# A change to a kernel

A Trainium2 kernel in Tile for eight cores. Each change is traced through the code before it is run; then its result is given, and at the end why.

## The inputs

From the reference program:

~~~python
kernel_name = 'mk_conv_preact_d2_conv_nchw96_cb91d3'
~~~

The reference program's inputs, by name, type and shape, before any split over the cores:

~~~text
x: bfloat16 [8, 96, 256, 256]
L0_conv_w_qkv: bfloat16 [288, 96]
L0_conv_w_proj: bfloat16 [96, 96]
L0_conv_gamma: bfloat16 [96]
L0_conv_beta: bfloat16 [96]
L1_conv_base_w: bfloat16 [96, 1, 5, 5]
L1_conv_base_b: bfloat16 [96]
L1_conv_base_scale: bfloat16 [1, 96, 1, 1]
L1_conv_wconv_w: bfloat16 [3, 384, 1, 5, 5]
L1_conv_wscale: bfloat16 [3, 1, 384, 1, 1]
~~~

## The kernel

This version passes the check below. Parts that the changes do not touch are left out, as marked.

~~~python
from contextlib import ExitStack
import numpy as np
import ml_dtypes
from concourse import mybir
import concourse.bass as bass
import concourse.tile as tile
BF = mybir.dt.bfloat16
F32 = mybir.dt.float32
A = mybir.AluOpType
AF = mybir.ActivationFunctionType
# ... lines 11 to 27 stand in the diff
    eye = np.eye(128)
    perm = np.zeros((96, 96))
    for h in range(8):
        for m in range(12):
            perm[h * 12 + m, m * 8 + h] = 1.0
    mask = np.zeros((96, 104))
    for c in range(96):
        for j in range(96):
            mask[c, j] = 1.0 if c // 12 == j % 8 else 0.0
        mask[c, 96 + c // 12] = 1.0
    hm = np.zeros((96, 8))
    for j in range(96):
        hm[j, j % 8] = 1.0
    cb = np.zeros((128, 128 + 96 + 104 + 8))
    cb[:, 0:128] = eye
    cb[:96, 128:224] = perm
    cb[:96, 224:328] = mask
    cb[:96, 328:336] = hm
    gm = np.zeros((96, 192), np.float32)
    for c in range(96):
        for d in range(96):
            gm[c, d] = 1.0 if c // 3 == d // 3 else 0.0
        gm[c, 96 + c] = 1.0
    return _bf(cb), gm
def dr(nc, a, name):
    return nc.inline_tensor(a, name=name)
def phase_a(tc, ins, xr, yr, st128, E, cst, wargs):
    from concourse.kernels.custom_comms.mesh import tile_mesh_allgather_device, tile_mesh_alltoall_device
    nc = tc.nc
    cb, gm = cst
    st_sb = st128[0:96, :]
    I128 = cb[:, 0:128]
    I96 = cb[0:96, 0:96]
    perm = cb[0:96, 128:224]
    mask = cb[0:96, 224:328]
# ... lines 63 to 71 stand in the diff
        with tc.sbuf_pool(name="wt", bufs=1) as wp:
            wq = wp.tile([96, 3, 96], BF, name="wq")
            nc.sync.dma_start(out=wq[:], in_=ins["L0_conv_w_qkv"][:, :].rearrange("(t o) c -> o t c", t=3))
            wpj = wp.tile([96, 96], BF, name="wpj")
            nc.sync.dma_start(out=wpj[:], in_=ins["L0_conv_w_proj"][:, :])
            WT32 = wp.tile([96, 288], F32, name="WT32")
            WpT = wp.tile([96, 96], BF, name="WpT")
            Wqk = wp.tile([97, 192], BF, name="Wqk")
            Wv = wp.tile([97, 96], BF, name="Wv")
            WqN = wp.tile([96, 97], BF, name="WqN")
            g32 = wp.tile([96, 193], F32, name="g32")
            with tc.psum_pool(name="p1w", bufs=1) as pw, tc.psum_pool(name="p1", bufs=4) as pp, \
                    tc.psum_pool(name="p1g", bufs=1) as pg, tc.sbuf_pool(name="s1", bufs=2) as s1, \
                    tc.psum_pool(name="p1b", bufs=2) as pb, tc.sbuf_pool(name="s1w", bufs=1) as s1w:
                pwt = pw.tile([96, 384], F32, name="pwt")
                for t in range(3):
                    nc.tensor.matmul(pwt[:, t * 96:t * 96 + 96], wq[:, t, :], perm if t < 2 else I96, start=True, stop=True)
                nc.tensor.matmul(pwt[:, 288:384], wpj[:], I96, start=True, stop=True)
                nc.vector.tensor_copy(WT32[:], pwt[:, 0:288])
                nc.vector.tensor_copy(WpT[:], pwt[:, 288:384])
                gram = pg.tile([128, 97], F32, name="gram")
                xins, xbt = {}, {}
                def load(wy):
                    if wy < 16:
                        xins[wy] = s1.tile([96, 4096], BF, name="xin")
                        nc.sync.dma_start(out=xins[wy][:], in_=x[0, :, 16 * wy:16 * wy + 16, :].rearrange("c r w -> c (r w)"))
                def reblock(wy):
                    if wy < 16:
                        xbt[wy] = s1.tile([96, 4096], BF, name="xb1")
                        nc.vector.tensor_copy(
                            xbt[wy][:].rearrange("c (X r w) -> c X r w", X=16, r=16),
                            xins.pop(wy)[:].rearrange("c (r X w) -> c X r w", X=16, r=16))
                        nc.scalar.dma_start(out=xs[:, wy, :], in_=xbt[wy][:])
                def transp(wy, i0):
                    for f in range(2):
                        pt = pp.tile([128, 4, 128], F32, name="pt")
                        for i in range(4):
                            n = i0 + 4 * f + i
                            nc.tensor.matmul(pt[:, i, 0:96], xbt[wy][:, n * 128:(n + 1) * 128], I96, start=True, stop=True)
                        dst = XT[i0 // 8][:, 0:96, :].rearrange("p c (i j) -> p i c j", j=16)[:, 4 * f:4 * f + 4, :, wy]
                        if (i0 // 4 + f) % 8 in (0, 1, 3, 4, 6):
                            nc.scalar.activation(dst, pt[:, :, 0:96], AF.Copy)
                        else:
                            nc.vector.tensor_copy(dst, pt[:, :, 0:96])
                def grams(wy, i0):
                    q = i0 // 8
                    for i in range(8):
                        idx = i * 16 + wy
                        nc.tensor.matmul(gram[:], XT[q][:, 0:128, idx], XT[q][:, 0:97, idx],
# ... lines 121 to 127 stand in the diff
                    for i0 in range(0, 32, 8):
                        transp(wy, i0)
# ... lines 130 to 135 stand in the diff
                        for k in range(8):
                            wb.step(wy // 8, 8 * (wy % 4) + k)
                while pend:
                    grams(*pend.pop(0))
                nc.vector.tensor_copy(g32[:, 0:97], gram[0:96, :])
                tmp = wp.tile([96, 96], F32, name="tmpd")
                nc.vector.tensor_tensor(tmp[:], g32[:, 0:96], gm[:, 96:192], A.mult)
                nc.vector.tensor_reduce(st_sb[:, 4:5], tmp[:], AX.X, A.add)
                nc.vector.tensor_copy(st_sb[:, 3:4], g32[:, 96:97])
                pgs = pw.tile([96, 2], F32, name="pwt")
                nc.tensor.matmul(pgs[:], gm[:, 0:96], st_sb[:, 3:5], start=True, stop=True)
                mv = wp.tile([96, 4], F32, name="mv")
                nc.vector.tensor_scalar(mv[:, 0:2], pgs[:], 1.0 / (3 * NPIX), None, A.mult)
                rstd, u = group_stats(nc, wp, mv[:, 0:1], mv[:, 1:2], "a")
                L = wp.tile([96, 97], F32, name="Lm")
                nc.vector.tensor_scalar(L[:, 0:96], gm[:, 96:192], rstd, None, A.mult)
                nc.vector.tensor_copy(L[:, 96:97], u)
                pa = pw.tile([97, 288], F32, name="pwt")
                nc.tensor.matmul(pa[:], L[:], WT32[:], start=True, stop=True)
                nc.vector.tensor_copy(Wqk[:], pa[:, 0:192])
                nc.vector.tensor_copy(Wv[:], pa[:, 192:288])
                pn = pw.tile([96, 97], F32, name="pwt")
                nc.tensor.matmul(pn[:], WT32[:, 0:96], L[:], start=True, stop=True)
                nc.vector.tensor_copy(WqN[:], pn[:])
            with tc.psum_pool(name="p2k", bufs=2) as pk, tc.psum_pool(name="p2g", bufs=1) as pg, \
                    tc.psum_pool(name="p2w", bufs=5) as pw, tc.sbuf_pool(name="s2", bufs=2) as s2, \
                    tc.sbuf_pool(name="s2b", bufs=1) as s2b, tc.sbuf_pool(name="s2q", bufs=5) as s4, \
# ... lines 163 to 173 stand in the diff
                NB = 2
                Ks = [s2b.tile([128, 8, 104], BF, name=f"Kb{i}") for i in range(NB)]
                for t in Ks:
                    nc.gpsimd.memset(t[:, :, 96:104], 1.0)
                gy = pg.tile([128, 193], F32, name="gy")
                G = {}
                groups = [(X, k) for X in range(16) for k in range(4)]
                NG = len(groups)
                def blk(gi, b):
                    return xbs[gi % NX][:, b * 128:(b + 1) * 128]
                def ldx(gi):
                    if gi < NG:
                        X, k = groups[gi]
                        nc.sync.dma_start(out=xbs[gi % NX][0:96, :].rearrange("c (w f) -> c w f", w=4),
                                          in_=xs[:, 4 * k:4 * k + 4, X * 256:X * 256 + 256])
                def sE(gi, h):
# ... lines 190 to 192 left out
                    for hf in range(2 * h, 2 * h + 2):
                        pq = pk.tile([128, 2, 192], F32, name="pq")
                        for b in range(2):
                            nc.tensor.matmul(pq[:, b, :], blk(gi, hf * 2 + b), Wqk[:], start=True, stop=True)
                        nc.scalar.activation(qk[:, 2 * hf:2 * hf + 2, :], pq[:], AF.Copy)
                def sSQ(gi):
# ... lines 199 to 201 left out
                    nc.vector.tensor_tensor(SQ[:], qf, qf, A.mult)
                def sTree(gi):
                    d = G[gi]
                    SQ = d["SQ"]
                    nc.gpsimd.tensor_tensor(SQ[:, :, 0:48], SQ[:, :, 0:48], SQ[:, :, 48:96], A.add)
                    nc.gpsimd.tensor_tensor(SQ[:, :, 0:24], SQ[:, :, 0:24], SQ[:, :, 24:48], A.add)
                    N2 = d["N2"] = s2.tile([128, 16, 8], F32, name="N2")
                    nc.gpsimd.tensor_tensor(N2[:], SQ[:, :, 0:8], SQ[:, :, 8:16], A.add)
                    nc.gpsimd.tensor_tensor(N2[:], N2[:], SQ[:, :, 16:24], A.add)
# ... lines 211 to 214 left out
                def sRK(gi):
# ... lines 216 to 218 left out
                    nc.scalar.activation(rk[:], LN[:, :, 1, :], AF.Exp, scale=-0.5)
                    nq = d["nq"] = s4.tile([128, 8, 8], F32, name="nq")
                    nc.scalar.activation(nq[:], LN[:, :, 0, :], AF.Exp, scale=0.5)
                def sK(gi):
# ... lines 223 to 225 left out
                    nc.vector.tensor_tensor(
                        K[:, :, 0:96].rearrange("p b (m h) -> p b m h", h=8),
                        d["qk"][:, :, 96:192].rearrange("p b (m h) -> p b m h", h=8),
                        rk[:].unsqueeze(2).broadcast_to([128, 8, 12, 8]), A.mult)
                def sB(gi):
# ... lines 231 to 233 left out
                    pG = pw.tile([128, 4, 104], F32, name="w")
                    for w in range(4):
                        for g in range(2):
                            idx = (2 * (X % 4) + g) * 16 + 4 * k + w
                            nc.tensor.matmul(pG[:, w, :], XT[X // 4][:, 0:128, idx], K[:, 2 * w + g, :], start=(g == 0), stop=(g == 1))
                    Gs = d["Gs"] = s2.tile([97, 416], BF, name="Gs")
                    nc.scalar.activation(Gs[:], pG[0:97].rearrange("p w f -> p (w f)"), AF.Copy)
                def sD1(gi):
                    d = G[gi]
                    pS = pw.tile([96, 4], F32, name="w")
                    pKV = pw.tile([96, 4, 104], F32, name="w")
# ... lines 245 to 248 left out
                    nc.vector.tensor_tensor(KVT[:], pKV[:], mask.unsqueeze(1).broadcast_to([96, 4, 104]), A.mult)
                    KS = d["KS"] = s2.tile([96, 4, 8], BF, name="KS")
                    nc.vector.scalar_tensor_tensor(KS[:], pS[:].unsqueeze(2).broadcast_to([96, 4, 8]), 1e-6,
                                                   hm.unsqueeze(1).broadcast_to([96, 4, 8]), A.add, A.mult)
                def sD2(gi):
                    d = G[gi]
                    pM = pw.tile([104, 4, 96], F32, name="w")
                    for w in range(4):
                        nc.tensor.matmul(pM[:, w, :], d["KVT"][:, w, :], WpT[:], start=True, stop=True)
                    pW = pw.tile([97, 32], F32, name="w")
# ... lines 259 to 263 left out
                def sF1(gi):
                    d = G[gi]
                    pD = pw.tile([128, 8, 8], F32, name="w")
# ... lines 267 to 269 left out
                    nc.vector.scalar_tensor_tensor(Dn[:], d["nq"][:], 256.0, pD[:], A.mult, A.add)
                def sF2(gi):
# ... lines 272 to 275 left out
                    nc.scalar.activation(rD[:], Dn[:], AF.Exp, scale=-1.0)
                def sQ(gi):
# ... lines 278 to 280 left out
                    nc.vector.tensor_tensor(
                        QS[:, :, 0:96].rearrange("p b (m h) -> p b m h", h=8),
                        d["qk"][:, :, 0:96].rearrange("p b (m h) -> p b m h", h=8),
                        rD[:].unsqueeze(2).broadcast_to([128, 8, 12, 8]), A.mult)
                def sQ2(gi):
                    d = G[gi]
                    nc.gpsimd.tensor_tensor(d["QS"][:, :, 96:104], d["nq"][:], d["rD"][:], A.mult)
                def sA(gi):
                    d = G[gi]
                    QTS = d["QTS"] = s2.tile([104, 8, 128], BF, name="QTS")
                    pT = pw.tile([104, 8, 128], BF, name="w")
# ... lines 292 to 294 left out
                def sC(gi):
                    d = G[gi]
                    X, k = groups[gi]
                    ydst = YT[X // 4][:, 0:96, :].rearrange("p c (g j) -> p j g c", j=16)
                    for hf in range(2):
                        pY = pw.tile([128, 4, 96], F32, name="w")
# ... lines 301 to 303 left out
                        nc.scalar.activation(ydst[:, j0:j0 + 2, g0:g0 + 2, :], pY[:].rearrange("p (w g) c -> p w g c", g=2), AF.Copy)
                def sZ(gi):
                    del G[gi]
                    X, k = groups[gi]
                    yt = YT[X // 4]
                    last4 = X % 4 == 3 and k == 3
                    for b in range(8):
                        w, g = b // 2, b % 2
                        idx = (2 * (X % 4) + g) * 16 + 4 * k + w
                        first = gi == 0 and b == 0
                        last = gi == NG - 1 and b == 7
                        nc.tensor.matmul(gy[:, 0:96], yt[:, :, idx], yt[:, 0:96, idx], start=first, stop=False)
                        nc.tensor.matmul(gy[:, 96:193], yt[:, :, idx], XT[X // 4][:, 0:97, idx], start=False, stop=last)
# ... lines 317 to 323 stand in the diff
                        f(gi)
                ldx(0), ldx(1)
                for t in range(NG + 6):
                    ldx(t + 2)
                    with tc.manual_schedule(engines={mybir.EngineType.PE, mybir.EngineType.Activation, mybir.EngineType.DVE}):
                        go(sSQ, t - 1)
                        go(lambda g: sE(g, 0), t)
                        go(sB, t - 3)
                        go(sA, t - 5)
                        go(sLN, t - 2)
                        go(lambda g: sE(g, 1), t)
                        go(sRK, t - 2)
                        go(sF1, t - 4)
                        go(sD1, t - 3)
                        go(sF2, t - 4)
                        go(sK, t - 2)
                        go(sQ, t - 4)
                        go(sZ, t - 6)
                        go(sC, t - 5)
                        go(sD2, t - 3)
                        go(sTree, t - 1)
# ... lines 345 to 351 stand in the diff
                nc.vector.tensor_reduce(st_sb[:, 1:2], tmp[:], AX.X, A.add)
# ... lines 353 to 360 stand in the diff
    o = pool.tile([96, 2, n], F32, name="gs_o" + nm)
    nc.vector.tensor_tensor(v[:, 0, :], mean, mean, A.mult)
    nc.vector.tensor_tensor(v[:, 1, :], msq, v[:, 0, :], A.subtract)
    nc.vector.tensor_scalar(v[:, 1, :], v[:, 1, :], 0.0, 1e-5, A.max, A.add)
    nc.scalar.activation(v[:, 1, :], v[:, 1, :], AF.Ln)
    nc.scalar.activation(o[:, 0, :], v[:, 1, :], AF.Exp, scale=-0.5)
    nc.vector.scalar_tensor_tensor(o[:, 1, :], mean, -1.0, o[:, 0, :], A.mult, A.mult)
    return o[:, 0, :], o[:, 1, :]
def const_b():
    T = np.zeros((125, 46 + 512), np.float32)
    Ar, Bc = T[:, :46].reshape(125, 2, 23), T[:, 46:].reshape(125, 16, 2, 16)
    for py in range(2):
        for ri in range(23):
# ... lines 374 to 381 left out
    for mx in range(16):
        for tx in range(2):
            for kx in range(16):
                sx, px = kx + 16 * tx - mx, mx % 2
                dx, sg = (sx + px) // 2, (-1) ** (px + (sx + px) % 2)
                for dy in range(5):
                    if 0 <= dx < 5:
                        for s in range(4):
                            Bc[s * 25 + dy * 5 + dx, mx, tx, kx] = sg if s % 2 else 1
                    if 0 <= sx - 2 < 5:
                        Bc[100 + dy * 5 + sx - 2, mx, tx, kx] = 1.0
# ... lines 393 to 400 left out
                        U[ys[a] * 16 + xs[b], a * 3 + b, oy * 16 + ox] = 0.5
    P = np.zeros((128, 4, 128), np.float32)
    R = np.zeros((128, 2, 2, 64), np.float32)
    for ky in range(8):
        for kx in range(16):
            k = ky * 16 + kx
            for dy in range(2):
                for dx in range(2):
                    P[k, dy * 2 + dx, (4 * dy + ky // 2) * 16 + 8 * dx + kx // 2] = 0.5
            if kx >= 4:
                R[k, ky // 4, 0, (ky % 4) * 16 + kx - 4] = 1.0
            else:
                R[k, ky // 4, 1, (ky % 4) * 16 + kx + 12] = 1.0
# ... lines 414 to 439 stand in the diff
        F = self.F = self.p.tile([125, 16, 2, 368], BF, name="F")
        A_ = self.T[:, 0:46].unsqueeze(1).unsqueeze(3).broadcast_to([125, 8, 46, 16])
        B_ = self.T[:, 46:558].rearrange("p (m t k) -> p m t k", m=16, t=2)
# ... lines 443 to 458 stand in the diff
        else:
            nc.vector.tensor_copy(dst, src)
        if k == 31:
            nc.scalar.dma_start(out=self.WD[:, tx], in_=self.WT[:])
def stats(tc, ins, E, gm, parx, pid, bcast):
    nc = tc.nc
    with tc.sbuf_pool(name="stp", bufs=1, reuse_waits="tile") as p, tc.psum_pool(name="stq", bufs=1, reuse_waits="tile") as pq:
        gb = p.tile([96, 2], BF, name="gb")
        nc.sync.dma_start(out=gb[:, 0:1], in_=ins["L0_conv_gamma"][:].unsqueeze(1))
        nc.sync.dma_start(out=gb[:, 1:2], in_=ins["L0_conv_beta"][:].unsqueeze(1))
        e = p.tile([96, 5, 8], F32, name="e")
        nc.vector.tensor_scalar(e[:], E[0:96, :, 0:5].rearrange("p b f -> p f b"), 1.0 / NPIX, None, A.mult)
        t = p.tile([96, 2], F32, name="tt")
        nc.vector.tensor_reduce(t[:], e[:, 0:2, :], AX.X, A.add)
        nc.vector.tensor_scalar(t[:], t[:], 0.125, None, A.mult)
        rs, u = group_stats(nc, p, t[:, 0:1], t[:, 1:2], "b")
        par = p.tile([96, 18], F32, name="par")
        a, bb = par[:, 0:1], par[:, 1:2]
        nc.vector.tensor_tensor(a, rs, gb[:, 0:1], A.mult)
        nc.vector.scalar_tensor_tensor(bb, u, gb[:, 0:1], gb[:, 1:2], A.mult, A.add)
        s12 = p.tile([96, 2, 8], F32, name="s12")
        w = p.tile([96, 2, 8], F32, name="w")
        sy, syy, syx, sx, sxx = (e[:, i, :] for i in range(5))
        nc.vector.scalar_tensor_tensor(w[:, 0, :], sy, a, sx, A.mult, A.add)
        nc.vector.tensor_scalar(s12[:, 0, :], w[:, 0, :], bb, None, A.add)
        nc.vector.scalar_tensor_tensor(w[:, 0, :], w[:, 0, :], 2.0, bb.broadcast_to([96, 8]), A.mult, A.add)
        nc.vector.scalar_tensor_tensor(w[:, 0, :], w[:, 0, :], bb, sxx, A.mult, A.add)
        nc.vector.tensor_scalar(w[:, 1, :], syy, a, None, A.mult)
        nc.vector.scalar_tensor_tensor(w[:, 1, :], syx, 2.0, w[:, 1, :], A.mult, A.add)
        nc.vector.scalar_tensor_tensor(s12[:, 1, :], w[:, 1, :], a, w[:, 0, :], A.mult, A.add)
        pg = pq.tile([96, 16], F32, name="pg2")
        nc.tensor.matmul(pg[:], gm[:, 0:96], s12[:].rearrange("p a b -> p (a b)"), start=True, stop=True)
        mv = p.tile([96, 16], F32, name="mv2")
        nc.vector.tensor_scalar(mv[:], pg[:], 1.0 / 3, None, A.mult)
# ... lines 493 to 533 stand in the diff
            for q in range(4):
                nc.vector.tensor_tensor(x2v[:, :, 8 * q:8 * q + 8, :], t[:, :, q, :].rearrange("p b (i j) -> p b i j", j=16),
                                        xt[:, :, q, cc, :].rearrange("p b (i j) -> p b i j", j=16), A.add)
# ... lines 537 to 545 stand in the diff
            Zv = ch[c]["Zv"]
            nc.vector.tensor_copy(E1[:, :, :, 1:16], Zv[:, :, 1].rearrange("p X (b j) -> p X b j", b=8)[:, :, :, 0:15])
            nc.vector.tensor_copy(S0[:, :, :, 0:15], Zv[:, :, 0].rearrange("p X (b j) -> p X b j", b=8)[:, :, :, 1:16])
        def low(c):
            d = ch[c]
            Zv = d["Zv"]
            W = lambda lev, ty, tx: Ws[c][:, tx, lev, ty, :]
            for h in range(2):
                p1 = pq.tile([128, 4, 8, 16], F32, name="sm")
                for k in range(4):
                    dy, dx = k // 2, k % 2
                    rhs = Zv.rearrange("p (A x) g f -> p A x g f", x=2)[:, 4 * h:4 * h + 4, dx, dy, :]
                    nc.tensor.matmul(p1[:].rearrange("p a b j -> p a (b j)"), P(dy, dx), rhs, start=(k == 0), stop=(k == 3))
                nc.scalar.activation(T1[:, 1 + 4 * h:5 + 4 * h, :, 1:17], p1[:], AF.Copy)
            yield
            p2 = pq.tile([128, 4, 8, 8], F32, name="sm")
            for k in range(4):
                dy, dx = k // 2, k % 2
                rhs = T1[:, 1:9, :, 1:17].rearrange("p (A x) b (j y) -> p A x b j y", x=2, y=2)[:, :, dx, :, :, dy]
                nc.tensor.matmul(p2[:], P(dy, dx), rhs, start=(k == 0), stop=(k == 3))
            nc.scalar.activation(T2[:, 1:5, :, 1:9], p2[:], AF.Copy)
            C1 = d["C1"] = sb.tile([128, 2, 9, 128], BF, name="C1")
            C2 = sb.tile([128, 5, 8, 9], BF, name="C2")
            pcs = []
            for a0 in range(0, 9, 3):
                pc = pq.tile([128, 3, 8, 17], F32, name="sm")
                pcs.append(pc)
                for k in range(4):
                    ty, tx = k // 2, k % 2
                    nc.tensor.matmul(pc[:], W(1, ty, tx), T1[:, a0 + tx:a0 + tx + 3, :, ty:ty + 17], start=(k == 0), stop=False)
                if a0 == 3:
                    p3 = pq.tile([128, 5, 8, 9], F32, name="sm")
                    for k in range(4):
                        ty, tx = k // 2, k % 2
                        nc.tensor.matmul(p3[:], W(2, ty, tx), T2[:, tx:tx + 5, :, ty:ty + 9], start=(k == 0), stop=(k == 3))
# ... lines 581 to 596 left out
        def outp(c, g, h, ob):
            d = ch[c]
            Zv, xg = d["Zv"], d["xg"]
            W = lambda ty, tx: Ws[c][:, tx, 0, ty, :]
            flat = lambda t: t.rearrange("p b j -> p (b j)")
            ps = pp.tile([128, 8, 8, 16], F32, name="ps")
            for part in range(2):
                for s in range(8):
                    X = 8 * h + s
                    todo = []
                    def add(lhsT, rhs, lo, hi, y0, y1):
                        todo.append((lhsT, rhs.rearrange("k (y x) -> k y x", x=16)[:, :, lo:hi], ps[:, s, y0:y1, lo:hi]))
                    if part == 0:
                        for tx in range(2):
                            Xt = X + tx
                            lo, hi = 8 * tx, 16
                            rlo, rhi = (0, 12) if tx == 0 else (12, 16)
                            if X == 15:
                                lo, hi, Xt = (0, 12, 15) if tx == 0 else (12, 16, 0)
                            z0, z1 = Zv[:, Xt, 0, :], Zv[:, Xt, 1, :]
                            if g == 0:
                                add(z0, W(0, tx), lo, hi, 0, 8)
                                add(z1, W(1, tx), lo, hi, 0, 8)
                                add(xg[:, Xt, 0, :], R(1, tx), rlo, rhi, 0, 4)
                                add(xg[:, Xt, 1, :], R(0, tx), rlo, rhi, 4, 8)
                            else:
                                add(z0, W(1, tx)[:, 64:128], lo, hi, 0, 4)
                                add(flat(E1[:, Xt]), W(0, tx)[:, 64:128], lo, hi, 0, 4)
                                add(z1, W(0, tx)[:, 0:64], lo, hi, 4, 8)
                                add(flat(S0[:, Xt]), W(1, tx)[:, 0:64], lo, hi, 4, 8)
                                add(xg[:, Xt, 0, :], R(0, tx), rlo, rhi, 0, 4)
                                add(xg[:, Xt, 1, :], R(1, tx), rlo, rhi, 4, 8)
                    else:
# ... lines 630 to 633 left out
                            xs_ = [(O, (X + 1) // 2, 0, 16)]
                        else:
                            xs_ = [(L, X // 2, 0, 4), (H, X // 2 + 1, 4, 16)]
                        for xc, X1, lo, hi in xs_:
                            if g == 0:
                                add(C1[:, 0, X1, :], U(L, xc)[:, 0:64], lo, hi, 0, 4)
                                add(C1[:, 1, X1, :], U(H, xc)[:, 64:128], lo, hi, 4, 8)
                            else:
                                add(C1[:, 0, X1, :], U(O, xc)[:, 64:128], lo, hi, 0, 4)
                                add(C1[:, 1, X1, :], U(O, xc)[:, 0:64], lo, hi, 4, 8)
                    for n, (l, r, o) in enumerate(todo):
                        nc.tensor.matmul(o, l, r, start=(part == 0 and n == 0 and s % 4 == 0), stop=(part == 1 and n == len(todo) - 1 and s % 4 == 3))
                if part == 0:
# ... lines 647 to 672 stand in the diff
                loadw(c + 1)
                next(lw)
                next(oa)
                next(lw)
                next(ob_)
# ... lines 678 to 694 stand in the diff
def pick_engines(src, dst, rank, n):
    from concourse.libnrt import get_dma_mask_from_physical
    m = get_dma_mask_from_physical(src, dst)
    e = [i for i in range(16) if m >> i & 1]
    k = (rank * n) % len(e)
    return sum(1 << i for i in (e + e)[k:k + n])
def send_root(tc, ld, src, stream, NE=4):
    from concourse.libnrt import PhysicalAddress, logical_to_physical_core_id
    with tc.collective(replica_groups=ALL8, shared_outs=[ld[:]], sems=1, stream=stream, alternate_barrier_sems=True) as cc:
        for arm in tc.SwitchCoreId([mybir.EngineType.Pool], n=256):
            rank = arm.logical % 8
            root = logical_to_physical_core_id(arm.logical - rank, arm.node_id_4, trn_type="TRN2")
            if rank:
                cc.remote_dma(ld[:, rank - 1, :], src, remote_sem=cc.sems[0], pid=PhysicalAddress.from_phys(root).pnc,
                              routing_id=arm.pa.rid, dma_engine_mask=pick_engines(arm.pa.phys, root, rank, NE))
            else:
                cc.wait_entry_barrier(synchronizes=[ld[:]])
                cc.wait_inc(cc.sems[0], 7 * NE, acquire=[ld[:]])
def kernel(tc, ins, outs):
    nc = tc.nc
    cbn, gmn = const_a()
    Fn, cb2n = const_b()
    nc.scalar.preload_act_table_set("natural_log_exp_and_others")
    pid = nc.sync.partition_id()
    DR = bass.MemoryType.DRAM
    with tc.sbuf_pool(name="cst", bufs=1) as cp, tc.tile_pool(name="xch", bufs=1, space=DR) as xd:
        cb = cp.tile([128, 336], BF, name="cb")
        nc.sync.dma_start(out=cb[:], in_=dr(nc, cbn, "c_cb")[:, :])
        gm = cp.tile([96, 192], F32, name="gmt")
        nc.sync.dma_start(out=gm[:], in_=dr(nc, gmn, "c_gm")[:, :])
# ... lines 725 to 758 stand in the diff
~~~

## The check

Each version is built for the chip and then run in the instruction-level simulator with its race detector on. The run must end, and the outputs must be finite and agree with the reference within bounds. A version can fail by a data race, a semaphore race, a deadlock, NaN or inf, wrong values, a read of memory that it has not written, or a refusal by the build. The simulator fills memory that was never written with NaN and refuses most reads of bytes that still belong to an earlier tile. Tile gives a tile its slot at its first write; tiles of one tag take their slots in the order in which the code first writes them, while other ready work may be reordered; a deadlock over slots is found when the kernel is built. The race detector takes semaphore waits and drains, with what follows from them, as order. Queue order serves between TensorE's matmuls and transposes, except in the row-tile case below; on another engine it does not order a compute instruction's write after an earlier compute instruction's read, whatever the distance. It also counts as data races, when nothing orders them, two engines on one PSUM bank and 32-partition quadrant, reads included; two matmuls from different row tiles of one tiling mode into one bank and quadrant; and two Pool instructions in which different Q7 cores both read or both write the same 16 partitions, the cores being counted from each operand's start partition. A wait on an engine's compute instruction covers its earlier compute instructions. Most reads of SBUF or PSUM bytes last written under another tensor's name are refused, padding included.

## Change 1, to the kernel above

~~~diff
--- before.py
+++ after.py
@@ -11,17 +11,13 @@
 AX = mybir.AxisListType
 ALL8 = [list(range(8))]
 NPIX = 65536
-NL = 3
+NL = 4
+NC = 13
+SLOTS = list(range(8, NC)) + list(range(8))
+PAIRS = [(8, 2), (10, 2), (12, 1), (0, 2), (2, 2), (4, 2), (6, 2)]
 def input_shard_spec():
     s = ("core_a", "core_b", "hbm")
-    return {
-        "x": (s, None, None, None),
-        "L1_conv_base_w": (s, None, None, None),
-        "L1_conv_base_b": (s,),
-        "L1_conv_base_scale": (None, s, None, None),
-        "L1_conv_wconv_w": (None, s, None, None, None),
-        "L1_conv_wscale": (None, None, s, None, None),
-    }
+    return {"x": (s, None, None, None)}
 def _bf(a):
     return np.ascontiguousarray(a, dtype=np.float32).astype(ml_dtypes.bfloat16)
 def const_a():
@@ -63,9 +59,11 @@
     hm = cb[0:96, 328:336]
     x = ins["x"]
     with tc.sbuf_pool(name="slots", bufs=1) as sp, tc.tile_pool(name="xsd", bufs=1, space=bass.MemoryType.DRAM) as dp:
-        XB = sp.tile([128, 4 * 97 + 31, 128], BF, name="xbig")
-        XT = [XB[:, 97 * q:97 * q + 128, :] for q in range(4)]
-        nc.gpsimd.memset(XB[:, 388:419, :], 0.0)
+        XB = sp.tile([128, 8 + 4 * 97 + 31, 128], BF, name="xbig")
+        XT = [XB[:, 8 + 97 * q:136 + 97 * q, :] for q in range(4)]
+        XS = [XB[:, 97 * q:97 * q + 8 * NC, :] for q in range(4)]
+        nc.gpsimd.memset(XB[:, 0:8, :], 0.0)
+        nc.gpsimd.memset(XB[:, 396:427, :], 0.0)
         for q in range(4):
             nc.gpsimd.memset(XT[q][:, 96, :], 1.0)
         xs = dp.tile([96, 16, 4096], BF, name="xs")
@@ -121,7 +119,6 @@
                                          start=(wy == 0 and i0 + i == 0), stop=(wy == 15 and i0 + i == 31))
                 load(0), load(1), reblock(0)
                 pend = []
-                wb = Weights(tc, ins, *wargs, s1w, pb, pw)
                 for wy in range(16):
                     load(wy + 2)
                     reblock(wy + 1)
@@ -130,6 +127,8 @@
                         pend.append((wy, i0))
                         if len(pend) > 2:
                             grams(*pend.pop(0))
+                    if wy == 0:
+                        wb = Weights(tc, *wargs, s1w, pb, pw)
                     if wy in (0, 8):
                         wb.table(wy // 8)
                     if wy % 8 >= 4:
@@ -163,11 +162,13 @@
                     tc.sbuf_pool(name="s2p", bufs=1) as s1p, tc.sbuf_pool(name="s2m", bufs=3) as s3:
                 NX = 7
                 xbs = [s2b.tile([97, 1024], BF, name=f"xb2_{i}") for i in range(NX)]
-                YB = s2b.tile([128, 128, 128], BF, name="ybig")
-                YT = [YB[:]] + XT[:3]
+                YB = s2b.tile([128, 136, 128], BF, name="ybig")
+                YT = [YB[:, 8:136, :]] + XT[:3]
+                YS = [YB[:, 0:8 * NC, :]] + XS[:3]
                 for t in xbs:
                     nc.gpsimd.memset(t[96:97, :], 1.0)
-                nc.gpsimd.memset(YB[:, 96:128, :], 0.0)
+                nc.gpsimd.memset(YB[:, 0:8, :], 0.0)
+                nc.gpsimd.memset(YB[:, 104:136, :], 0.0)
                 sel = s2b.tile([97, 1], BF, name="sel")
                 nc.gpsimd.memset(sel[:], 0.0)
                 nc.gpsimd.memset(sel[96:97, :], 1.0)
@@ -317,7 +318,7 @@
                     if last4 and gi < NG - 1:
                         send_y(X // 4)
                 def send_y(q):
-                    tile_mesh_alltoall_device(tc, yr[q][:], YT[q][:, 0:96, :].rearrange("p (s c) i -> p s (c i)", s=8),
+                    tile_mesh_alltoall_device(tc, yr[q][:], YS[q].rearrange("p (s c) i -> p s (c i)", s=8),
                                               replica_groups=ALL8, stream="x")
                 def go(f, gi):
                     if 0 <= gi < NG:
@@ -345,7 +346,7 @@
                         go(sQ2, t - 4)
                     if t % 8 == 7 and t < 32:
                         q = t // 8
-                        tile_mesh_alltoall_device(tc, xr[q][:], XT[q][:, 0:96, :].rearrange("p (s c) i -> p s (c i)", s=8),
+                        tile_mesh_alltoall_device(tc, xr[q][:], XS[q].rearrange("p (s c) i -> p s (c i)", s=8),
                                                   replica_groups=ALL8, stream="x")
                 nc.vector.tensor_copy(g32[:], gy[0:96, :])
                 nc.vector.tensor_tensor(tmp[:], g32[:, 0:96], gm[:, 96:192], A.mult)
@@ -353,8 +354,9 @@
                 nc.vector.tensor_copy(st_sb[:, 0:1], g32[:, 192:193])
                 nc.vector.tensor_tensor(tmp[:], g32[:, 96:192], gm[:, 96:192], A.mult)
                 nc.vector.tensor_reduce(st_sb[:, 2:3], tmp[:], AX.X, A.add)
-                tile_mesh_allgather_device(tc, E[:], st128[:], "R P F -> S P R F", replica_groups=ALL8, stream="e")
-                send_y(3)
+                with tc.manual_schedule(engines={mybir.EngineType.Pool}):
+                    tile_mesh_allgather_device(tc, E[:], st128[:], "R P F -> S P R F", replica_groups=ALL8, stream="e")
+                    send_y(3)
 def group_stats(nc, pool, mean, msq, nm):
     n = mean.shape[-1]
     v = pool.tile([96, 2, n], F32, name="gs_v" + nm)
@@ -414,26 +416,30 @@
     cb = np.concatenate([U.reshape(128, -1), P.reshape(128, -1), R.reshape(128, -1)], 1)
     return _bf(T), _bf(cb)
 class Weights:
-    def __init__(self, tc, ins, WD, cb, Td, p, pp, pq):
+    def __init__(self, tc, WD, cb, Td, wsrc, pid, p, pp, pq):
         nc = self.nc = tc.nc
         self.p, self.pp, self.WD, self.n = p, pp, WD, 0
-        w36 = p.tile([36, 4, 25], BF, name="w36")
-        s36 = p.tile([36, 4], BF, name="s36")
-        bw = p.tile([12, 25], BF, name="bw")
-        bs = p.tile([12, 1], BF, name="bs")
+        N = 3 * NC
+        w = p.tile([N, 4, 25], BF, name="w39")
+        sc = p.tile([N, 4], BF, name="s39")
+        bw = p.tile([NC, 25], BF, name="bw")
+        bs = p.tile([NC, 1], BF, name="bs")
         self.T = p.tile([125, 558], BF, name="Ttab")
+        wcP, scP, bwP, bsP = wsrc
+        own = bass.ds(pid * NC, NC)
         nc.scalar.dma_start(out=self.T[:], in_=Td[:, :])
-        nc.scalar.dma_start(out=w36[:], in_=ins["L1_conv_wconv_w"][:, :, 0, :, :].rearrange("l (c s) y x -> (l c) s (y x)", s=4))
-        nc.scalar.dma_start(out=s36[:], in_=ins["L1_conv_wscale"][:, 0, :, 0, 0].rearrange("l (c s) -> (l c) s", s=4))
-        nc.scalar.dma_start(out=bw[:], in_=ins["L1_conv_base_w"][:, 0, :, :].rearrange("c y x -> c (y x)"))
-        nc.scalar.dma_start(out=bs[:], in_=ins["L1_conv_base_scale"][0, :, 0, 0].unsqueeze(1))
-        W = p.tile([36, 125], BF, name="W36")
+        for l in range(3):
+            nc.sync.dma_start(out=w[l * NC:(l + 1) * NC].rearrange("c s t -> c (s t)"), in_=wcP[l, own, :])
+            nc.sync.dma_start(out=sc[l * NC:(l + 1) * NC], in_=scP[l, own, :])
+        nc.sync.dma_start(out=bw[:], in_=bwP[own, :])
+        nc.sync.dma_start(out=bs[:], in_=bsP[own, :])
+        W = p.tile([N, 125], BF, name="W39")
         nc.gpsimd.memset(W[:], 0.0)
-        nc.gpsimd.tensor_tensor(W[:, 0:100].rearrange("p (s t) -> p s t", s=4), w36[:], s36[:].unsqueeze(2).broadcast_to([36, 4, 25]), A.mult)
-        nc.gpsimd.tensor_tensor(W[0:12, 100:125], bw[:], bs[:].broadcast_to([12, 25]), A.mult)
-        pt = pq.tile([125, 36], F32, name="pwt")
-        nc.tensor.matmul(pt[:], W[:], cb[0:36, 0:36], start=True, stop=True)
-        self.WR = p.tile([125, 36], BF, name="WR")
+        nc.gpsimd.tensor_tensor(W[:, 0:100].rearrange("p (s t) -> p s t", s=4), w[:], sc[:].unsqueeze(2).broadcast_to([N, 4, 25]), A.mult)
+        nc.gpsimd.tensor_tensor(W[0:NC, 100:125], bw[:], bs[:].broadcast_to([NC, 25]), A.mult)
+        pt = pq.tile([125, N], F32, name="pwt")
+        nc.tensor.matmul(pt[:], W[:], cb[0:N, 0:N], start=True, stop=True)
+        self.WR = p.tile([125, N], BF, name="WR")
         nc.vector.tensor_copy(self.WR[:], pt[:])
     def table(self, tx):
         nc = self.nc
@@ -443,16 +449,16 @@
         Fv = F[:].rearrange("p m a (r k) -> p m (a r) k", k=16)
         for h in range(2):
             nc.gpsimd.tensor_tensor(Fv[:, 8 * h:8 * h + 8], A_, B_[:, 8 * h:8 * h + 8, tx, :].unsqueeze(2).broadcast_to([125, 8, 46, 16]), A.mult)
-        self.WT = self.p.tile([128, 12, 3, 2, 128], BF, name="WT")
+        self.WT = self.p.tile([128, NC, 3, 2, 128], BF, name="WT")
     def step(self, tx, k):
         nc = self.nc
         ty, my, h = k // 16, k // 2 % 8, k % 2
         pw = self.pp.tile([128, 8, 64], F32, name="pwb")
         o = (8 * ty - my + 7) * 16
         for mx in range(8):
-            nc.tensor.matmul(pw[:, mx, 0:36], self.F[:, 8 * h + mx, my % 2, o:o + 128], self.WR[:], start=True, stop=True)
+            nc.tensor.matmul(pw[:, mx, 0:3 * NC], self.F[:, 8 * h + mx, my % 2, o:o + 128], self.WR[:], start=True, stop=True)
         dst = self.WT[:, :, :, ty, my * 16 + h * 8:my * 16 + h * 8 + 8].rearrange("p c l m -> p l c m")
-        src = pw[:, :, 0:36].rearrange("p m (l c) -> p l c m", c=12)
+        src = pw[:, :, 0:3 * NC].rearrange("p m (l c) -> p l c m", c=NC)
         self.n += 1
         if self.n % 2:
             nc.scalar.activation(dst, src, AF.Copy)
@@ -493,41 +499,49 @@
         r2, n2 = group_stats(nc, p, mv[:, 0:8], mv[:, 8:16], "c")
         nc.vector.tensor_copy(par[:, 2:10], r2)
         nc.vector.tensor_copy(par[:, 10:18], n2)
-        nc.sync.dma_start(out=parx[:], in_=par[:])
-        nc.sync.dma_start(out=bcast[:], in_=parx[bass.ds(pid * 12, 12), :].rearrange("c f -> (c f)").partition_broadcast(128))
-def phase_b(tc, ins, xr, yr, WD, cb, par, bias, emit, stats_):
+        nc.sync.dma_start(out=parx[8:104], in_=par[:])
+        nc.sync.dma_start(out=bcast[:], in_=parx[bass.ds(pid * NC, NC), :].rearrange("c f -> (c f)").partition_broadcast(128))
+def phase_b(tc, ins, xr, yr, WD, cb, par_, bias, emit, stats_):
     nc = tc.nc
     U = lambda a, b: cb[:, (a * 3 + b) * 128:(a * 3 + b + 1) * 128]
     P = lambda dy, dx: cb[:, 1152 + (dy * 2 + dx) * 128:1152 + (dy * 2 + dx + 1) * 128]
     R = lambda h, tx: cb[:, 1664 + (2 * h + tx) * 64:1664 + (2 * h + tx) * 64 + 64]
     O, L, H = 0, 1, 2
     with tc.sbuf_pool(name="bs", bufs=1, reuse_waits="tile") as sb, tc.sbuf_pool(name="bw", bufs=2, reuse_waits="tile") as sw, \
-            tc.sbuf_pool(name="bo", bufs=3, reuse_waits="tile") as so, tc.sbuf_pool(name="bx", bufs=2, reuse_waits="tile") as sx, \
+            tc.sbuf_pool(name="bo", bufs=3, reuse_waits="tile") as so, \
             ExitStack() as ctx:
         T1 = sb.tile([128, 10, 8, 18], BF, name="T1")
         T2 = sb.tile([128, 6, 8, 10], BF, name="T2")
         E1 = sb.tile([128, 16, 8, 16], BF, name="E1")
         S0 = sb.tile([128, 16, 8, 16], BF, name="S0")
         ch, io, Ws = {}, {}, {}
-        def load(p):
-            if p < 6:
-                for a in "xy":
-                    io[a, p] = sx.tile([128, 8, 4, 2, 128], BF, name=a + "t")
+        pid_a = nc.scalar.partition_id()
+        xts = [sb.tile([128, 8, 4, 2, 128], BF, name="xt")]
+        yts = [sb.tile([128, 8, 4, 2, 128], BF, name=f"yt{i}") for i in range(2)]
+        wcs = [sb.tile([128, 2, 3, 2, 128], BF, name=f"Wc{i}") for i in range(2)]
+        def load(a, p):
+            if p < 7:
+                c0, n = PAIRS[p]
+                kw = {"cond": pid_a > 0} if p > 2 else {}
+                t = io[a, p] = xts[0] if a == "x" else yts[p % 2]
                 for q in range(4):
-                    for a, r in (("x", xr), ("y", yr)):
-                        nc.scalar.dma_start(out=io[a, p][:, :, q].rearrange("p b c i -> p b (c i)"), in_=r[q][:, :, p * 256:(p + 1) * 256])
-        def loadw(c):
-            if c < 12:
-                Ws[c] = sw.tile([128, 2, 3, 2, 128], BF, name="Wc")
-                nc.scalar.dma_start(out=Ws[c][:], in_=WD[:, :, c])
+                    src = (xr if a == "x" else yr)[q][:, :, c0 * 128:(c0 + n) * 128]
+                    nc.scalar.dma_start(out=t[:, :, q, 0:n].rearrange("p b c i -> p b (c i)"), in_=src, **kw)
+        def loadw(li):
+            if li < NC:
+                Ws[li] = wcs[li % 2]
+                kw = {"cond": pid_a > 0} if li > 4 else {}
+                nc.scalar.dma_start(out=Ws[li][:], in_=WD[:, :, SLOTS[li]], **kw)
         def prep(c):
-            if c >= 12:
+            if c >= NC:
                 return
-            d, cc = ch.setdefault(c, {}), c % 2
-            xt, yt = io["x", c // 2], io["y", c // 2]
+            d = ch.setdefault(c, {})
+            p, cc = (c // 2, c % 2) if c < 5 else ((c + 1) // 2, (c + 1) % 2)
+            xt, yt = io["x", p], io["y", p]
+            par = par_[:, SLOTS[c]:SLOTS[c] + 1, :]
             t = yt[:, :, :, cc, :]
-            nc.vector.tensor_scalar(t[:, 0:5], t[:, 0:5], par[:, c, 0:1], par[:, c, 1:2], A.mult, A.add)
-            nc.scalar.activation(t[:, 5:8], t[:, 5:8], AF.Identity, scale=par[:, c, 0:1], bias=par[:, c, 1:2])
+            nc.vector.tensor_scalar(t[:, 0:5], t[:, 0:5], par[:, 0, 0:1], par[:, 0, 1:2], A.mult, A.add)
+            nc.scalar.activation(t[:, 5:8], t[:, 5:8], AF.Identity, scale=par[:, 0, 0:1], bias=par[:, 0, 1:2])
             x2 = d["x2"] = sw.tile([128, 32, 128], BF, name="x2")
             Z = d["Z"] = sw.tile([128, 32, 128], BF, name="Z")
             x2v = x2[:].rearrange("p i (b j) -> p b i j", b=8)
@@ -537,9 +551,9 @@
             for b in range(8):
                 zb, xb = Z[:, :, b * 16:b * 16 + 16], x2[:, :, b * 16:b * 16 + 16]
                 if b % 3 == 1:
-                    nc.scalar.activation(zb, xb, AF.Identity, scale=par[:, c, 2 + b:3 + b], bias=par[:, c, 10 + b:11 + b])
+                    nc.scalar.activation(zb, xb, AF.Identity, scale=par[:, 0, 2 + b:3 + b], bias=par[:, 0, 10 + b:11 + b])
                 else:
-                    nc.vector.tensor_scalar(zb, xb, par[:, c, 2 + b:3 + b], par[:, c, 10 + b:11 + b], A.mult, A.add)
+                    nc.vector.tensor_scalar(zb, xb, par[:, 0, 2 + b:3 + b], par[:, 0, 10 + b:11 + b], A.mult, A.add)
             d["Zv"] = Z[:].rearrange("p (X g) f -> p X g f", g=2)
             d["xg"] = x2[:].rearrange("p (X g) f -> p X g f", g=2)
         def shifted(c):
@@ -647,26 +661,25 @@
                     yield
             ns = 8 if h == 0 else 7
             dst = ob[:, :, 4 + 128 * h:4 + 128 * h + 16 * ns].rearrange("p y (s x) -> p s y x", x=16)
-            nc.scalar.activation(dst, ps[:, 0:ns], AF.Identity, bias=bias[:, c:c + 1])
+            nc.scalar.activation(dst, ps[:, 0:ns], AF.Identity, bias=bias[:, SLOTS[c]:SLOTS[c] + 1])
             if h == 1:
-                nc.vector.tensor_scalar(ob[:, :, 244:256], ps[:, 7, :, 0:12], bias[:, c:c + 1], None, A.add)
-                nc.vector.tensor_scalar(ob[:, :, 0:4], ps[:, 7, :, 12:16], bias[:, c:c + 1], None, A.add)
+                nc.vector.tensor_scalar(ob[:, :, 244:256], ps[:, 7, :, 0:12], bias[:, SLOTS[c]:SLOTS[c] + 1], None, A.add)
+                nc.vector.tensor_scalar(ob[:, :, 0:4], ps[:, 7, :, 12:16], bias[:, SLOTS[c]:SLOTS[c] + 1], None, A.add)
             yield
         for t in (T1, T2):
             nc.vector.memset(t[:], 0.0)
         nc.vector.memset(E1[:, :, :, 0], 0.0)
         nc.vector.memset(S0[:, :, :, 15], 0.0)
-        load(0)
+        load("x", 0)
+        load("y", 0)
         loadw(0)
         stats_()
-        load(1)
         pp = ctx.enter_context(tc.psum_pool(name="bp", bufs=2, reuse_waits="tile"))
         pq = ctx.enter_context(tc.psum_pool(name="bq", bufs=4, reuse_waits="tile"))
-        order = {mybir.EngineType.PE, mybir.EngineType.Activation, mybir.EngineType.DVE}
-        with tc.manual_schedule(engines=order):
+        with tc.manual_schedule(engines={mybir.EngineType.PE, mybir.EngineType.Activation, mybir.EngineType.DVE}):
             prep(0)
-        for c in range(12):
-            with tc.manual_schedule(engines=order):
+            load("y", 1)
+            for c in range(NC):
                 obs = [so.tile([128, 8, 256], BF, name="ob") for _ in range(2)]
                 lw = low(c)
                 oa, ob_ = outp(c, 0, 0, obs[0]), outp(c, 0, 1, obs[0])
@@ -678,17 +691,20 @@
                 next(lw)
                 next(oa)
                 next(ob_)
-            emit(c, 0, obs[0])
-            with tc.manual_schedule(engines=order):
+                emit(c, 0, obs[0])
                 shifted(c)
                 prep(c + 1)
-                if c % 2 == 0 and c:
-                    load(c // 2 + 1)
                 for h in range(2):
                     o = outp(c, 1, h, obs[1])
                     next(o)
                     next(o)
-            emit(c, 1, obs[1])
+                emit(c, 1, obs[1])
+                if c + 1 in (1, 3, 4, 6, 8, 10):
+                    p = (c + 1) // 2 + 1 if c + 1 < 4 else (c + 2) // 2 + 1
+                    if c + 1 == 4:
+                        p = 3
+                    load("x", p)
+                    load("y", p + 1)
 def store_rows(eng, dst, g, h, src, **kw):
     f = 1024 * (1 + h) if g == 0 else 3072 * h
     eng.dma_start(out=dst.rearrange("b (j y) x -> b j (y x)", j=16)[:, :, f:f + 1024], in_=src, **kw)
@@ -725,34 +741,45 @@
         st128 = cp.tile([128, 8], F32, name="st")
         nc.gpsimd.memset(st128[:], 0.0)
         E = cp.tile([128, 8, 8], F32, name="E")
-        bcast = cp.tile([128, 12, 18], F32, name="bcast")
-        bias16 = cp.tile([128, 12], BF, name="bias16")
-        nc.sync.dma_start(out=bias16[:], in_=ins["L1_conv_base_b"][:].partition_broadcast(128))
-        bias = cp.tile([128, 12], F32, name="bias")
+        bcast = cp.tile([128, NC, 18], F32, name="bcast")
+        bias16 = cp.tile([128, NC], BF, name="bias16")
+        bias = cp.tile([128, NC], F32, name="bias")
+        wcP = xd.tile([3, 104, 100], BF, name="wcP")
+        scP = xd.tile([3, 104, 4], BF, name="scP")
+        bwP = xd.tile([104, 25], BF, name="bwP")
+        bsP = xd.tile([104, 1], BF, name="bsP")
+        bbP = xd.tile([104, 1], BF, name="bbP")
+        for lo in (0, 8):
+            n = 96 if lo else 8
+            nc.gpsimd.dma_start(out=wcP[:, lo:lo + n, :], in_=ins["L1_conv_wconv_w"][:, 0:4 * n, 0, :, :].rearrange("l (c s) y x -> l c (s y x)", s=4))
+            nc.gpsimd.dma_start(out=scP[:, lo:lo + n, :], in_=ins["L1_conv_wscale"][:, 0, 0:4 * n, 0, 0].rearrange("l (c s) -> l c s", s=4))
+            nc.gpsimd.dma_start(out=bwP[lo:lo + n, :], in_=ins["L1_conv_base_w"][0:n, 0, :, :].rearrange("c y x -> c (y x)"))
+            nc.gpsimd.dma_start(out=bsP[lo:lo + n, :], in_=ins["L1_conv_base_scale"][0, 0:n, 0, 0].unsqueeze(1))
+            nc.gpsimd.dma_start(out=bbP[lo:lo + n, :], in_=ins["L1_conv_base_b"][0:n].unsqueeze(1))
+        nc.sync.dma_start(out=bias16[:], in_=bbP[bass.ds(pid * NC, NC), :].rearrange("c f -> (c f)").partition_broadcast(128))
         nc.vector.tensor_copy(bias[:], bias16[:])
-        xr = [xd.tile([128, 8, 1536], BF, name=f"xr{q}") for q in range(4)]
-        yr = [xd.tile([128, 8, 1536], BF, name=f"yr{q}") for q in range(4)]
-        parx = xd.tile([96, 18], F32, name="parx")
-        WD = xd.tile([128, 2, 12, 3, 2, 128], BF, name="WD")
-        phase_a(tc, ins, xr, yr, st128, E, (cb, gm), (WD, cb, dr(nc, Fn, "c_F")))
+        xr = [xd.tile([128, 8, 128 * NC], BF, name=f"xr{q}") for q in range(4)]
+        yr = [xd.tile([128, 8, 128 * NC], BF, name=f"yr{q}") for q in range(4)]
+        parx = xd.tile([104, 18], F32, name="parx")
+        nc.sync.dma_start(out=parx[0:8, 0:8], in_=st128[0:8, :])
+        nc.sync.dma_start(out=parx[0:8, 8:16], in_=st128[0:8, :])
+        nc.sync.dma_start(out=parx[0:8, 16:18], in_=st128[0:8, 0:2])
+        WD = xd.tile([128, 2, NC, 3, 2, 128], BF, name="WD")
+        phase_a(tc, ins, xr, yr, st128, E, (cb, gm), (WD, cb, dr(nc, Fn, "c_F"), (wcP, scP, bwP, bsP), pid))
         with tc.sbuf_pool(name="wtp", bufs=1, reuse_waits="tile") as wp:
             cb2 = wp.tile([128, 1152 + 512 + 256], BF, name="cb2")
             nc.sync.dma_start(out=cb2[:], in_=dr(nc, cb2n, "c_cb2")[:, :])
-            outs_d = outs if isinstance(outs, dict) else {}
-            if not outs_d:
-                land = [wp.tile([128, 7, 1024], BF, name=f"land{i}") for i in range(NL)]
+            land = [wp.tile([128, 7, 1024], BF, name=f"land{i}") for i in range(NL)]
             unit = [0]
-            def emit(c, g, ob):
+            def emit(li, g, ob):
+                c, o = SLOTS[li], outs[0]
                 for h in range(2):
                     src = ob[:, 4 * h:4 * h + 4, :].rearrange("p y x -> p (y x)")
-                    if outs_d:
-                        store_rows(nc.sync, outs_d["o"][:, c], g, h, src)
-                        continue
                     k = unit[0] = unit[0] + 1
                     ld = land[k % NL]
                     send_root(tc, ld, src, ("o", k % NL))
-                    o = outs[0]
-                    store_rows(nc.sync, o[:, c], g, h, src, cond=(pid == 0))
+                    if c >= 8:
+                        store_rows(nc.sync, o[:, c - 8], g, h, src, cond=(pid == 0))
                     for r in range(1, 8):
-                        store_rows(nc.sync, o[:, 12 * r + c], g, h, ld[:, r - 1, :], cond=(pid == 0))
+                        store_rows(nc.sync, o[:, NC * r - 8 + c], g, h, ld[:, r - 1, :], cond=(pid == 0))
             phase_b(tc, ins, xr, yr, WD, cb2, bcast, bias, emit, lambda: stats(tc, ins, E, gm, parx, pid, bcast))
~~~

### Trace

1. The hunks, in order.
 - Constants: NL 3→4, NC=13, SLOTS, PAIRS; only x stays sharded.
 - XB grows to 427 rows; XT shifts by 8; XS gives 104-row views.
 - Weights is built after wy=0's transposes instead of before the loop.
 - YB grows to 136 rows; YT shifts by 8 and YS views are added.
 - The all-to-alls send XS and YS; the last allgather and send_y(3) go under a Pool manual schedule.
 - Weights takes its rows from padded DRAM copies at `pid * NC`; N=39.
 - parx becomes 104 rows.
 - phase_b uses fixed xts, yts and wcs tiles, conditional loads and SLOTS indexing; emit moves inside the manual schedule.
 - kernel adds wcP, scP, bwP, bsP, bbP, zero rows in parx, and output index `NC * r - 8 + c`.

2. Channel map. Padded slot s holds channel s-8, and core r owns slots 13r to 13r+12, so local c is channel 13r-8+c. Core 0 has channels 0 to 4 at c=8..12, stored at `c - 8`. Core 1 starts at channel 5 and core 7 ends at 91+12-8=95. All 96 are stored once, and core 0's c<8 is not stored.

3. XB views. XT[q] channel j is row 8+97q+j; XS[q] row 8+j is row 97q+8+j, the same byte. The last view XS[3] ends at 395. XT[3] ends at 427, the tile's end. The ones row of XT[3] is 395, and the memset 396:427 covers the rest. Rows 0:8 have their own memset.

4. Are XS[q]'s eight leading rows written? For q=1 they are rows 97..104: XT[0] channels 89..95 and the ones row 104. For q=0 they are zeros. YS[0] leads with YB 0:8, zeroed; YB 8:104 is YT[0], and 104:136 is zeroed, so the 128-row operand of gy is written. All bytes are finite, under the name that reads them.

5. Does the overlap race? The x send q=1, queued at t=15, now reads XT[0]'s tail, which sC overwrites as YT[1] from gi=16, at t=21. The send stands earlier in the code, so Tile orders the write behind it through the shared XB tile. For q=2 the send is at t=23 and the write at t=37; for q=3, t=31 and t=53. The send's data is complete before its tick ends and needs no later ACT work, so neither race nor cycle appears. YS[2] reads YT[1]'s tail, final after gi=31.

6. Transfer shapes. 104 rows split as s=8, c=13 give [128,8,1664], equal to xr and yr. With c0=8, n=2 a load takes columns 1024:1280 into [128,8,256]; with c0=12, n=1, columns 1536:1664. All stay in bounds.

7. Padded weights. lo=0, n=8 copies channels 0..7 into rows 0..7; lo=8, n=96 fills 8..103. `0:4*n` of wconv covers 32 and 384 rows. Every row is written before the `own` reads, and Tile tracks the DRAM tiles. The Sync loads use the Sync `pid`.

8. Weights products. w rows l*13+c match W39. Both Pool products start at partition 0, so core counting is unchanged. pt [125,39] uses 156 bytes of the pwt slot. In step, the stride 64 holds 39 columns, and 8*64*4=2048 bytes is one bank. `(l c)` with c=13 matches. WT and WD both carry 13.

9. pwt has one buffer. Is the new order of first writes closed? The tile pwt is read by two DVE copies before the loop; pt is written after wy=0's transposes, and its reader is the WR copy; pgs follows. No slot is held across a later need. `wb.table(0)` follows construction at wy=0.

10. Parameters. parx rows 0:8 get columns 0:8, 8:16 and 16:18 from st128[0:8], zeroed by memset and read before the statistics write it, with a tracked dependency. Rows 8:104 get par. So core 0's dummy channels have scale and bias zero, finite.

11. prep's pairs. c=0,1→p0; 2,3→p1; 4→p2, cc 0; 5→(3,0), 6→(3,1); 7→(4,0); 12→(6,1). SLOTS[5]=0 matches PAIRS[3]=(0,2), and SLOTS[12]=7 matches (6,2).

12. Load timing.
 - Start: x0, y0, then y1 after prep(0).
 - End of c=0: p=1, x1 and y2; prep(1), the last reader of x0 and y0, precedes, and y2 takes yt0.
 - End of c=2: p=2, x2 and y3, after prep(3).
 - End of c=3: p=3, x3 and y4, after prep(4).
 - End of c=5: p=4, x4 and y5. c=7: x5, y6. c=9: x6, and y7 falls to `p < 7`.
 Each prep finds its pair: prep(5) in iteration 4 has x3 and y3; prep(11) in iteration 10 has x6 and y6.

13. Could core 0's skipped loads leave unwritten bytes? The condition begins at p=3. xt was fully written by x0, yt0 by y0 and yt1 by y1. wcs[0] and wcs[1] were written by li=0 and 1, while skips begin at li=5. Stale values are finite, dummy y becomes zero, and the results are not stored. The condition uses a Scalar-side id on Scalar DMAs, the form of the Sync conditional stores.

14. Weight double buffering. loadw(c+1) overwrites the slot of c-1, whose last matmuls lie in the previous iteration. The write waits for PE work placed earlier, with no cycle.

15. emit inside the manual schedule of PE, ACT and DVE uses Pool and Sync, outside that set; send_y already runs from sZ under the same set. ob has three slots: c=0 takes two, c=1 the third and the first again, whose send was queued earlier. 52 sends over four streams give 13 each, identically on all cores.

16. Pool order of allgather then send_y(3): the statistics come from DVE and the sends need finished YT data; neither needs the other.

17. Space. Weight phase: XB 109,312, s1 32,768, F 23,552, WT 19,968, Ttab 1,116 and roughly 8 KB of small tiles, near 195 KB against about 208 KiB. Phase B: land 57,344, x/y 49,152, x2/Z 32,768, ob 12,288 and the rest near 31 KB, about 182 KB. The attention phase grows about 4 KB, and its total cannot be formed from the printed lines.

18. `outs[0]` replaces the dict branch. The kept gather path indexed all 96 channels of `outs[0]`, which agrees.

19. Weighing. No fault was found. The riskiest new access is XS[1] reading XT[0]'s tail before sC rewrites it, closed by the common tile XB and the code order t=15 before t=21. What remains is the unprinted space total and conditional loads on Scalar. The forecast is a pass.

Verdict before the run: it passes the check (chance of passing: 77 in 100).

### Result

The version passed the check.

## Why change 1 passed

A near version read memory that it had not written, or went out of bounds:

~~~text
concourse.bass_interp.WorkerFailure: Worker process crashed during simulation: 1 (exit code 1)
Worker 1 raised RuntimeError: Attempt to read data for sbuf tensor yt_15693 (id: 1091) accessed memory that's potentially conflicting with
- yt_10457 (line 523, id: 1066)
~~~

From that version to this one:

~~~diff
--- before.py
+++ after.py
@@ -509,5 +509,5 @@
     O, L, H = 0, 1, 2
     with tc.sbuf_pool(name="bs", bufs=1, reuse_waits="tile") as sb, tc.sbuf_pool(name="bw", bufs=2, reuse_waits="tile") as sw, \
-            tc.sbuf_pool(name="bo", bufs=3, reuse_waits="tile") as so, tc.sbuf_pool(name="bx", bufs=2, reuse_waits="tile") as sx, \
+            tc.sbuf_pool(name="bo", bufs=3, reuse_waits="tile") as so, \
             ExitStack() as ctx:
         T1 = sb.tile([128, 10, 8, 18], BF, name="T1")
@@ -517,9 +517,12 @@
         ch, io, Ws = {}, {}, {}
         pid_a = nc.scalar.partition_id()
+        xts = [sb.tile([128, 8, 4, 2, 128], BF, name="xt")]
+        yts = [sb.tile([128, 8, 4, 2, 128], BF, name=f"yt{i}") for i in range(2)]
+        wcs = [sb.tile([128, 2, 3, 2, 128], BF, name=f"Wc{i}") for i in range(2)]
         def load(a, p):
             if p < 7:
                 c0, n = PAIRS[p]
                 kw = {"cond": pid_a > 0} if p > 2 else {}
-                t = io[a, p] = (sx if a == "y" else sb).tile([128, 8, 4, 2, 128], BF, name=a + "t")
+                t = io[a, p] = xts[0] if a == "x" else yts[p % 2]
                 for q in range(4):
                     src = (xr if a == "x" else yr)[q][:, :, c0 * 128:(c0 + n) * 128]
@@ -527,5 +530,5 @@
         def loadw(li):
             if li < NC:
-                Ws[li] = sw.tile([128, 2, 3, 2, 128], BF, name="Wc")
+                Ws[li] = wcs[li % 2]
                 kw = {"cond": pid_a > 0} if li > 4 else {}
                 nc.scalar.dma_start(out=Ws[li][:], in_=WD[:, :, SLOTS[li]], **kw)
~~~

The easiest place to break is core 0's skipped loads. `kw = {"cond": pid_a > 0} if p > 2 else {}` leaves out `load("x", 3)` and `load("y", 3)` there, yet `prep(5)` still runs on every core and reads `io["y", 3]`.

The line that keeps this legal is `t = io[a, p] = xts[0] if a == "x" else yts[p % 2]`. Every load reuses one of three fixed tiles. The unconditional loads of x0, y0 and y1 filled each whole tile under the same name, so a skipped load leaves old, finite bytes that belong to the tile being read. `wcs` does the same from li=5. Core 0's dummy results never matter: `if c >= 8` keeps them from the output.

The near version made a fresh tile per load, `(sx if a == "y" else sb).tile(...)`. Pair 3 then had a new name over an earlier tile's slot, and on core 0 no write came. `prep` reads `yt` first, so the message names `yt_15693` against `yt_10457`; likely these are y3 and y1, since `sx` had two buffers. The message does not tie worker 1 to a core.

The deciding rule is the checker's: most reads of SBUF or PSUM bytes last written under another tensor's name are refused. The check's text states it, and the message reports a case of it.

The trace in hindsight. The forecast was right. Step 13 decided it: it asked whether core 0's skipped loads leave unwritten bytes, and closed that with the full unconditional writes of `xt`, `yt0`, `yt1` and the two `wcs` tiles. Step 19 nevertheless ranked the `XS[1]` overlap as the riskiest access, where the near version's failure points to the conditional loads. The pass settles the doubts left open there, the unprinted space total and the conditional Scalar loads, for the build and the simulator; the chip was not run.

To carry over. When a load becomes conditional while its reader still runs on every core, check that the destination is a lasting tile already fully written under the same name, not a fresh tile from a rotating pool.
